# A change to a kernel

A Trainium2 kernel in raw Bass. Each change is traced through the code before it is run; then its result is given, and at the end why.

## The inputs

From the reference program:

~~~python
kernel_name = 'mk_gps_d1_gnn_r32_e59c22'
~~~

The reference program's inputs, by name, type and shape:

~~~text
x: float32 [50000, 256]
src: int32 [50000]
dst: int32 [50000]
edge_attr_64: float32 [50000, 64]
L0_gnn_W_edge: float32 [64, 64]
L0_gnn_W_n2m: float32 [128, 256]
L0_gnn_Wq: float32 [128, 128]
L0_gnn_bq: float32 [128]
L0_gnn_Wk: float32 [128, 128]
L0_gnn_bk: float32 [128]
L0_gnn_Wv: float32 [128, 128]
L0_gnn_bv: float32 [128]
L0_gnn_We: float32 [128, 64]
L0_gnn_Wskip: float32 [128, 128]
L0_gnn_bskip: float32 [128]
L0_gnn_Wbeta: float32 [1, 384]
L0_gnn_W_m2n: float32 [256, 128]
L0_mix_wq: float32 [256, 256]
L0_mix_bq: float32 [256]
L0_mix_wk: float32 [256, 256]
L0_mix_bk: float32 [256]
L0_mix_wv: float32 [256, 256]
L0_mix_bv: float32 [256]
L0_mix_wo: float32 [256, 256]
L0_mix_bo: float32 [256]
L0_ffn_weight: float32 [256, 256]
L0_ffn_bias: float32 [256]
~~~

## The kernel

This version passes the check below. Parts that the changes do not touch are left out, as marked.

~~~python
from contextlib import ExitStack
import concourse.bass as bass
from concourse import mybir
F32 = mybir.dt.float32
F32R = mybir.dt.float32r
BF16 = mybir.dt.bfloat16
I32 = mybir.dt.int32
ALU = mybir.AluOpType
ACT = mybir.ActivationFunctionType
AX_X = mybir.AxisListType.X
P = 128
N, D = 50000, 256
E, R = 50000, 64
C, H = 128, 4
HC = C // H
MH = 8
MC = D // MH
DC = D // P
T = 4
U = T * P
NU = -(-N // U)
LAST = N - U
DUP = (NU - 1) * U - LAST
EPS = 1e-5
BIG = 1e30
# ... lines 26 to 31 stand in the diff
assert N == E and C == P and NU <= P and DUP % T == 0
class Step:
    def __init__(self, i, k, total, cycle=2, apart=None):
        self.i, self.k, self.total, self.cycle, self.apart = i, k, total, cycle, apart
        self.j = cycle * i + k
        self.s = k % 2
        self.static = isinstance(i, int)
    def slot(self, n):
        return self.k % n
    def back(self, n):
        k = (self.k - n) % self.cycle
        return Step(self.i + (self.k - n - k) // self.cycle, k, self.total, self.cycle, self.apart)
    def ahead(self, n):
        return self.back(-n)
    def wait_count(self, eng, semaphore, value):
        wait = eng.wait_ge(semaphore, value)
        if self.apart is not None:
# ... lines 49 to 53 left out
    def wait(self, eng, semaphore, per_step=1):
        self.wait_count(eng, semaphore, (self.j + 1) * per_step)
    def wait_free(self, eng, semaphore, per_step=1, slots=2):
        if not self.static or self.j >= slots:
            self.wait_count(eng, semaphore, (self.j - slots + 1) * per_step)
# ... lines 59 to 77 left out
def unit_rows(dram, st):
    if st.last():
        return dram[LAST:LAST + U, :]
    if st.static:
        return dram[st.j * U:(st.j + 1) * U, :]
    return dram[bass.ds(st.j * U, U), :]
# ... lines 84 to 87 left out
def half_rows(dram, st):
    u = half_unit(st)
    if st.static:
        first = LAST if u == NU - 1 else u * U
        rows = dram[first:first + U, :]
    else:
        rows = dram[bass.ds(u * U, U), :]
    return rows.rearrange("(p h t) d -> h p t d", h=2, t=2)[st.s]
class Split:
    def __init__(self, t, name, shape):
        self.high, self.low = t.sb(name + "_high", shape, F32R), t.sb(name + "_low", shape, F32R)
    def fill(self, nc, dve, frm, semaphore, done):
        nc.vector.tensor_copy(self.high[:], frm).then_inc(semaphore, 1)
        dve.wait_ge(semaphore, done + 1)
        nc.vector.tensor_tensor(self.low[:], frm, self.high[:], ALU.subtract).then_inc(semaphore, 1)
def split_matmul(nc, out, lhs, rhs, cols, row, start, stop):
    nc.tensor.matmul(out, lhs.low[cols], rhs.high[row], start=start, stop=False)
    nc.tensor.matmul(out, lhs.high[cols], rhs.low[row], start=False, stop=False)
    return nc.tensor.matmul(out, lhs.high[cols], rhs.high[row], start=False, stop=stop)
class Tools:
# ... lines 108 to 110 left out
    def sb(self, name, shape, dt=F32):
        return self.ctx.enter_context(self.nc.sbuf_tensor(name, shape, dt))
    def psum(self, name, shape, dt=F32):
        return self.ctx.enter_context(self.nc.psum_tensor(name, shape, dt))
    def sem(self, name):
        semaphore = self.ctx.enter_context(self.nc.semaphore(name))
        self.numbers.append(semaphore.num)
        return semaphore
    def clear(self):
        numbers = sorted(self.numbers)
        firsts = [n for n in numbers if n - 1 not in numbers]
        lasts = [n for n in numbers if n + 1 not in numbers]
        with self.nc.Block() as block:
            @block.gpsimd
            def _(pool):
                for first, last in zip(firsts, lasts):
                    pool.sem_clear(range(first, last + 1))
    def sems(self, *names):
# ... lines 129 to 139 stand in the diff
        t = Tools(nc, ctx)
        n2m_nat = t.sb("n2m_nat", [P, D])
        kvqs_nat = t.sb("kvqs_nat", [P, 4, P])
        we_nat = t.sb("we_nat", [P, R])
        wedge_nat = t.sb("wedge_nat", [R, 2, R])
        m2n_nat = t.sb("m2n_nat", [P, DC, P])
        ffn_nat = t.sb("ffn_nat", [P, DC, D])
        ffn_mean = t.sb("ffn_mean", [P, DC])
        ffn_less = t.sb("ffn_less", [P, DC])
        ffn_mid = t.sb("ffn_mid", [P, DC, D])
        weT = t.sb("weT", [R, C])
        skipT = t.sb("skipT_nat", [P, C])
        mixq, mixk = t.sb("mixq_nat", [P, DC, D]), t.sb("mixk_nat", [P, DC, D])
        b_k = t.sb("b_k", [P, D])
        b_rows = t.sb("b_rows", [P, 3, D])
        b_first = t.sb("b_first", [P, 3, D])
        b_second = t.sb("b_second", [P, 3, D])
        b_high = t.sb("b_high", [P, 3, D], F32R)
        b_round = t.sb("b_round", [P, 3, D], F32R)
        b_low = t.sb("b_low", [P, 3, D])
        two_rows = t.sb("two_rows", [P, 1])
        wbeta = t.sb("wbeta", [P, 3, C])
        src_i = t.sb("src_i", [NU, U], I32)
        dst_i = t.sb("dst_i", [NU, U], I32)
        prev_i = t.sb("prev_i", [NU, 1], I32)
        next_i = t.sb("next_i", [NU, 1], I32)
        src_f = t.sb("src_f", [NU, U])
# ... lines 167 to 173 stand in the diff
        psA = t.psum("setup_psA", [P, 512])
        psB = t.psum("setup_psB", [P, 512])
        psC = t.psum("setup_psC", [P, 512])
        psD = t.psum("setup_psD", [P, 512])
        psE = t.psum("setup_psE", [P, 512])
        psF = t.psum("setup_psF", [P, 512])
        psG = t.psum("setup_psG", [P, 512])
        psH = t.psum("setup_psH", [P, 512])
        weights_in, index_in, edges_filled, const_set, const_done = t.sems(
            "weights_in", "index_in", "edges_filled", "const_set", "const_done")
        weights_turned, weT_ready, edgeT_ready, cols_turned, rows_turned = t.sems(
            "weights_turned", "weT_ready", "edgeT_ready", "cols_turned", "rows_turned")
        vec, dst_ready, rows_ready, parts = t.sems("setup_vec", "dst_ready", "rows_ready", "bias_parts")
        skip_nat, skip_done, edge_zero = t.sems("skip_turned", "skip_done", "edge_zero")
        sel_set, split, fills_set, edge_set, fills_out, n2m_copied, ffn_centred = t.sems(
            "sel_set", "weights_split", "fills_set", "edge_set", "fills_out", "n2m_copied", "ffn_centred")
        loads = [
            (n2m_nat[:], A["L0_gnn_W_n2m"]),
            (we_nat[:], A["L0_gnn_We"]),
            (wedge_nat[:, 0, :], A["L0_gnn_W_edge"]),
            (wedge_nat[:, 1, :], A["L0_gnn_W_edge"]),
            (m2n_nat[:], A["L0_gnn_W_m2n"].rearrange("(c p) m -> p c m", c=DC)),
            (ffn_nat[:], A["L0_ffn_weight"].rearrange("(c p) i -> p c i", c=DC)),
            (mixq[:], A["L0_mix_wq"].rearrange("(c p) o -> p c o", c=DC)),
            (mixk[:], A["L0_mix_wk"].rearrange("(c p) o -> p c o", c=DC)),
            (K.mixv[:], A["L0_mix_wv"].rearrange("(c p) o -> p c o", c=DC)),
            (K.mixo[:], A["L0_mix_wo"].rearrange("(c p) o -> p c o", c=DC)),
            (wbeta[:].rearrange("p a c -> p (a c)"), A["L0_gnn_Wbeta"].to_broadcast([P, 3 * C])),
        ]
        for n, w in enumerate(("Wk", "Wv", "Wq", "Wskip")):
# ... lines 204 to 212 left out
        src, dst = A["src"], A["dst"]
        index_loads = [
            (src_i[0:NU - 1, :], units(src)), (src_i[NU - 1:NU, :], row_of(src[LAST:N])),
            (dst_i[0:NU - 1, :], units(dst)), (dst_i[NU - 1:NU, :], row_of(dst[LAST:N])),
            (prev_i[1:NU - 1, :], dst[U - 1:(NU - 2) * U].rearrange("(u e) -> u e", e=1)[::U]),
            (prev_i[NU - 1:NU, :], row_of(dst[LAST - 1:LAST])),
            (next_i[0:NU - 1, :], dst[U:(NU - 1) * U + 1].rearrange("(u e) -> u e", e=1)[::U]),
        ]
        with nc.Block() as block:
            @block.sync
            def _(sp):
                sp.wait_ge(edges_filled, 2)
                for to, frm in index_loads:
                    sp.dma_start(to, frm, allow_slow_non_contiguous=True).then_inc(index_in, 16)
# ... lines 227 to 233 stand in the diff
            def _(pool):
                nc.gpsimd.memset(K.edgeT[:], 0.0).then_inc(edge_zero, 1)
                nc.gpsimd.memset(prev_i[:], -1).then_inc(edges_filled, 1)
                nc.gpsimd.memset(next_i[:], -1).then_inc(edges_filled, 1)
                nc.gpsimd.memset(K.ident[:], 1.0).then_inc(const_set, 1)
                nc.gpsimd.memset(K.head_mask[:], 1.0).then_inc(const_set, 1)
                nc.gpsimd.memset(sel_w[:], 0.0).then_inc(const_set, 1)
                nc.gpsimd.memset(sel_m[:], 1.0).then_inc(const_set, 1)
                nc.gpsimd.memset(K.not_done[:], 1.0).then_inc(const_set, 1)
                nc.gpsimd.memset(K.last_unit[:], 1.0).then_inc(const_set, 1)
                nc.gpsimd.memset(K.neg_half[:], -0.5).then_inc(const_set, 1)
                nc.gpsimd.memset(K.minus_one[:], -1.0).then_inc(const_set, 1)
                pool.wait_ge(const_set, 8)
                nc.gpsimd.affine_select(out=K.ident[:], in_=K.ident[:], compare_op=ALU.is_equal, fill=0.0,
                                        base=0, pattern=[[-1, P]], channel_multiplier=1).then_inc(const_done, 1)
                mask = K.head_mask[:].rearrange("p (g e) -> p g e", e=MC)
                nc.gpsimd.affine_select(out=mask, in_=mask, compare_op=ALU.is_ge, fill=0.0, base=0,
                                        pattern=[[-MC, P // MC], [0, MC]],
                                        channel_multiplier=1).then_inc(const_set, 1)
                pool.wait_ge(const_set, 9)
                nc.gpsimd.affine_select(out=mask, in_=mask, compare_op=ALU.is_ge, fill=0.0, base=MC - 1,
                                        pattern=[[MC, P // MC], [0, MC]],
                                        channel_multiplier=-1).then_inc(const_done, 1)
                sel = sel_w[:].rearrange("h (g c) -> h g c", c=HC)
                for part in range(3):
                    nc.gpsimd.affine_select(out=sel, in_=sel, compare_op=ALU.not_equal, fill=1.0, base=-part * H,
                                            pattern=[[-1, H], [0, HC]], channel_multiplier=1).then_inc(sel_set, 1)
# ... lines 261 to 267 stand in the diff
                pool.wait_ge(edge_set, 1)
                nc.gpsimd.iota(K.pos_cols[:, NU - 1, T:2 * T], [[P, T]], base=LAST, channel_multiplier=1)
                nc.gpsimd.affine_select(out=K.not_done[:], in_=K.not_done[:], compare_op=ALU.is_ge, fill=0.0,
                                        base=-(DUP // T), pattern=[[0, 1]],
                                        channel_multiplier=1).then_inc(const_done, 1)
                for col, op in ((0, ALU.is_equal), (1, ALU.not_equal)):
                    nc.gpsimd.affine_select(out=K.last_unit[:, col:col + 1], in_=K.last_unit[:, col:col + 1],
                                            compare_op=op, fill=0.0, base=-(NU - 1), pattern=[[0, 1]],
# ... lines 276 to 281 stand in the diff
                nc.vector.tensor_copy(dst_f[:, 0:1], prev_i[:])
                nc.vector.tensor_copy(dst_f[:, U + 1:U + 2], next_i[:]).then_inc(dst_ready, 1)
                dve.wait_ge(dst_ready, 1)
                nc.vector.tensor_tensor(K.same[:], dst_f[:, 1:U + 2], dst_f[:, 0:U + 1],
                                        ALU.is_equal).then_inc(vec, 1)
                dve.wait_ge(vec, 1)
                nc.vector.tensor_scalar(K.pen[:], K.same[:], -1.0, BIG, ALU.add, ALU.mult).then_inc(vec, 1)
                nc.vector.tensor_scalar(keep[:], K.same[:, 1:U + 1], float(NOWHERE), None,
                                        ALU.mult).then_inc(vec, 1)
                dve.wait_ge(vec, 3)
                nc.vector.tensor_tensor(row_f[:], keep[:], dst_f[:, 1:U + 1], ALU.add).then_inc(rows_ready, 1)
                dve.wait_ge(cols_turned, 3)
                for cols, ps in ((K.src_cols[:], psE), (K.dst_cols[:], psF), (K.pos_cols[:, :, 0:T], psG)):
                    nc.vector.tensor_copy(cols.rearrange("p u t -> p t u"),
# ... lines 296 to 342 left out
            def _(pe):
# ... lines 344 to 361 left out
                pe.wait_ge(ffn_centred, 2 + DC)
                for i in range(DC):
                    for o in range(DC):
                        mm = nc.tensor.transpose(psC[:, i * D + o * P:i * D + (o + 1) * P],
                                                 ffn_mid[:, o, i * P:(i + 1) * P], K.ident[:])
                mm.then_inc(weights_turned, 1)
                pe.wait_ge(weT_ready, 1)
                pe.wait_ge(skip_nat, 1)
                for c in range(DC):
                    mm = nc.tensor.matmul(psD[:, P + c * C:P + (c + 1) * C], n2m_nat[:, c * P:(c + 1) * P], skipT[:],
                                          start=True, stop=True)
                mm.then_inc(skip_done, 1)
                nc.tensor.matmul(psH[:, 0:C], wedge_nat[:].rearrange("p a r -> p (a r)"), weT[:], start=True, stop=True
# ... lines 375 to 380 stand in the diff
                nc.scalar.copy(K.n2mT[:].rearrange("p c m -> p (c m)"), psB[:, 0:D]).then_inc(n2m_copied, 1)
                act.wait_ge(edgeT_ready, 1)
                act.wait_ge(edge_zero, 1)
                for half in range(2):
                    rows = slice(half * R, (half + 1) * R)
                    nc.scalar.copy(K.edgeT[rows, half, :], psH[rows, 0:C])
        t.clear()
def row_of(v):
    return v.rearrange("(a n) -> a n", a=1)
def project(nc, A, K):
    with ExitStack() as ctx:
        t = Tools(nc, ctx)
        xt = [t.sb(f"pj_x{s}", [P, T, D]) for s in range(4)]
        xn = [t.sb(f"pj_xn{s}", [P, T, D]) for s in range(2)]
        bn = [t.sb(f"pj_bn{s}", [P, T, 6]) for s in range(2)]
        mv = [t.sb(f"pj_mv{s}", [P, T, 2]) for s in range(2)]
        ve = [t.sb(f"pj_ve{s}", [P, T]) for s in range(2)]
        mr = [t.sb(f"pj_mr{s}", [P, T, 2]) for s in range(2)]
# ... lines 399 to 405 stand in the diff
        x_in, tabs_out = t.slots("pj_x_in", 4), t.slots("pj_tabs_out")
        pos_out, pos_done = K.project_pos_out, t.sem("pj_pos_done")
        bn_done, mv_done, ve_done, pow_done, mr_done, xn_done, stat_done = t.sems(
            "pj_bn_done", "pj_mv_done", "pj_ve_done", "pj_pow_done", "pj_mr_done", "pj_xn_done", "pj_stat_done")
        T_done, T_copied, m_done, m_high, m_low, p_done, p_added = t.sems(
            "pj_T_done", "pj_T_copied", "pj_m_done", "pj_m_high", "pj_m_low", "pj_p_done", "pj_p_added")
        def tiles(dram, st):
            return unit_rows(dram, st).rearrange("(p t) d -> p t d", t=T)
        def kv_of(st):
            return pr[st.s][:, 0:2 * T * C].rearrange("p (t d) -> p t d", t=T)
        def q_of(st):
            return pr[st.s][:, 2 * T * C:3 * T * C].rearrange("p (t d) -> p t d", t=T)
        with nc.Block() as block:
            @block.sync
            def _(sp):
                def load(st):
                    st.wait_free(sp, xn_done, T, slots=4)
                    sp.dma_start(xt[st.slot(4)][:], tiles(A["x"], st)).then_inc(x_in[st.slot(4)], 16)
                def body(st):
# ... lines 425 to 428 left out
                        load(st.ahead(2))
                    done = st.back(5)
                    if done.valid():
                        done.wait(sp, p_added, T)
                        if done.last():
                            done.back(1).wait_dma(sp, tabs_out, 2)
                        sp.dma_start(tiles(K.kv_tab, done), kv_of(done)).then_inc(tabs_out[done.s], 16)
                        sp.dma_start(tiles(K.q_tab, done), q_of(done)).then_inc(tabs_out[done.s], 16)
                sweep(sp, NU, 6, 5, body, cycle=4, reach=2)
                for s in range(2):
                    sp.wait_ge(tabs_out[s], 16 * 2 * (NU // 2))
            @block.vector
            def _(dve):
# ... lines 442 to 448 stand in the diff
                            nc.vector.bn_stats(bn[st.s][:, n, :], xt[st.slot(4)][:, n, :]).then_inc(bn_done, 1)
                        st.wait_free(dve, mr_done)
                        for n in range(T):
                            dve.wait_ge(bn_done, st.j * T + n + 1).then_inc(K.dve_waits, 1)
                            nc.vector.bn_aggr(mv[st.s][:, n, :], bn[st.s][:, n, :]).then_inc(mv_done, 1)
                    mid = st.back(3)
                    if mid.valid():
                        mid.wait(dve, m_high)
                        mid.wait_free(dve, p_done, T)
                        nc.vector.tensor_tensor(mT[mid.s].low[:], psM[mid.s][:], mT[mid.s].high[:], ALU.subtract
                                                ).then_inc(m_low, 1)
                    done = st.back(4)
                    if done.valid():
                        done.wait_dma_free(dve, tabs_out, 2)
                        for n in range(0, T, 2):
                            dve.wait_ge(p_done, done.j * T + n + 2)
                            for to, lo, hi in ((kv_of(done), 0, 2 * C), (q_of(done), 2 * C, 3 * C)):
                                nc.vector.tensor_tensor(
                                    to[:, n:n + 2, :], psP[:, n:n + 2, lo:hi],
                                    K.b_kvqs[:, lo:hi].rearrange("p (a d) -> p a d", a=1).to_broadcast([P, 2, hi - lo]),
                                    ALU.add).then_inc(p_added, 1)
                    if st.valid():
                        st.wait(dve, pow_done)
                        st.wait_free(dve, stat_done)
                        st.wait_free(dve, xn_done, T)
# ... lines 474 to 479 stand in the diff
                def body(st):
                    if st.valid():
                        st.wait(pool, mv_done, T)
                        nc.gpsimd.tensor_scalar(ve[st.s][:], mv[st.s][:, :, 1], EPS, None, ALU.add).then_inc(ve_done, 1)
                        st.wait_free(pool, mr_done)
                        st.wait_free(pool, stat_done)
                        st.wait_free(pool, xn_done, T)
                        st.wait(pool, ve_done)
                        nc.gpsimd.tensor_tensor(mr[st.s][:, :, 0], ve[st.s][:], K.neg_half[:], ALU.pow
                                                ).then_inc(pow_done, 1)
                    kept = st.back(1)
                    if kept.valid():
                        kept.wait(pool, mr_done)
                        nc.gpsimd.tensor_copy(K.stat_at(kept.j), mr[kept.s][:].rearrange("p t a -> p (t a)")
                                              ).then_inc(stat_done, 1)
                    if st.valid():
# ... lines 496 to 502 stand in the diff
            @block.tensor
            def _(pe):
                def body(st):
                    if st.valid():
                        st.wait(pe, xn_done, T)
                        if not (st.static and st.j == 0):
                            pe.wait_ge(T_copied, st.j * DC)
                        for c in range(DC):
                            for n in range(T):
                                mm = nc.tensor.transpose(psT[c][:, n * P:(n + 1) * P],
                                                         xn[st.s][:, n, c * P:(c + 1) * P], K.ident[:])
                        mm.then_inc(T_done, 1)
                    mid = st.back(1)
# ... lines 516 to 533 left out
            def _(act):
                def normalise(st, lo, hi):
                    if lo == 0:
# ... lines 537 to 539 left out
                    for n in range(lo, hi):
# ... lines 541 to 563 left out
def attend(nc, A, K):
    with ExitStack() as ctx:
# ... lines 566 to 582 left out
        idx = [t.sb(f"at_idx{s}", [P, 2, T], I32) for s in range(6)]
# ... lines 584 to 592 left out
        skip_added = t.sem("at_skip_added")
# ... lines 594 to 599 left out
        def edge_tiles(dram, st):
            return unit_rows(dram, st).rearrange("(p t) d -> p t d", t=T)
        with nc.Block() as block:
            @block.sync
            def _(sp):
# ... lines 605 to 610 left out
                def body(st):
# ... lines 612 to 628 left out
                    if late.valid():
                        late.wait(sp, scT_copied)
                        rows = H * T
                        to = (K.score_tab[late.j * rows:(late.j + 1) * rows, :] if late.static else
                              K.score_tab[bass.ds(late.j * rows, rows), :])
# ... lines 634 to 640 left out
            def _(pool):
# ... lines 642 to 645 left out
                def gather(st):
                    st.wait(pool, idx_done)
                    st.wait_free(pool, kj_done, slots=6)
                    for n in range(T):
                        nc.gpsimd.indirect_dma_start(
                            out=kv[st.slot(6)][:, n, :], out_offset=None, in_=K.kv_tab[:, :],
                            in_offset=bass.IndirectOffsetOnAxis(ap=idx[st.slot(6)][:, 0, n:n + 1], axis=0),
                            ).then_inc(kv_in[st.slot(6)], 16)
                    st.wait_free(pool, prod_done, slots=6)
                    for n in range(T):
                        nc.gpsimd.indirect_dma_start(
                            out=qd[st.slot(6)][:, n, :], out_offset=None, in_=K.q_tab[:, :],
                            in_offset=bass.IndirectOffsetOnAxis(ap=idx[st.slot(6)][:, 1, n:n + 1], axis=0),
# ... lines 659 to 664 left out
            def _(dve):
                def index(st):
                    st.wait_dma_free(dve, kv_in, T)
                    st.wait_dma_free(dve, qd_in, T)
                    nc.vector.tensor_copy(idx[st.slot(6)][:, 0, :], K.cols_at(K.src_cols, st.j))
                    nc.vector.tensor_copy(idx[st.slot(6)][:, 1, :], K.cols_at(K.dst_cols, st.j)).then_inc(idx_done, 1)
# ... lines 671 to 1025 left out
                for d in range(DC):
                    ins = nc.vector.tensor_tensor(kvm[:, d, :], kvm[:, d, :], K.head_mask[:], ALU.mult)
                ins.then_inc(kvm_ready, 1)
                dve.wait_ge(ks_turned, 1)
                nc.vector.tensor_copy(K.ksum[:], psS[:].rearrange("p c d -> p (c d)"))
                dve.wait_ge(g_done, 1)
                K.G.fill(nc, dve, psG[:], vec, 1)
        t.clear()
def aggregate(nc, A, K):
    with ExitStack() as ctx:
        t = Tools(nc, ctx)
        vj = [t.sb(f"ag_vj{s}", [P, T, C]) for s in range(4)]
        wg = [t.sb(f"ag_wg{s}", [P, U], BF16) for s in range(4)]
        vT = [t.sb(f"ag_vT{s}", [P, U]) for s in range(2)]
# ... lines 1040 to 1046 stand in the diff
        psR = [t.psum(f"ag_psR{s}", [P, T, C]) for s in range(2)]
        vj_in, wg_in, rows_out = t.slots("ag_vj_in", 4), t.slots("ag_wg_in", 4), t.slots("ag_rows_out", 4)
        v_turned, v_copied, w_spread, msg_done, run_done, run_turned, rows_done, pos_done = t.sems(
            "ag_v_turned", "ag_v_copied", "ag_w_spread", "ag_msg_done", "ag_run_done", "ag_run_turned",
            "ag_rows_done", "ag_pos_done")
        pos_out, wg_zero = K.aggregate_pos_out, t.sem("ag_wg_zero")
        with nc.Block() as block:
            @block.sync
            def _(sp):
                sp.wait_ge(wg_zero, 4)
                def load(st):
                    st.wait_free(sp, v_turned, slots=4)
                    sp.dma_start(vj[st.slot(4)][:], unit_rows(K.vj_tab, st).rearrange("(p t) d -> p t d", t=T)
                                 ).then_inc(vj_in[st.slot(4)], 16)
                    st.wait_free(sp, w_spread, slots=4)
                    frm = (K.wgt_tab[st.j * WR:(st.j + 1) * WR, :] if st.static else
                           K.wgt_tab[bass.ds(st.j * WR, WR), :])
# ... lines 1064 to 1105 left out
            def _(act):
                def body(st):
                    if st.valid():
                        st.wait(act, v_turned)
                        st.wait_free(act, msg_done)
                        nc.scalar.copy(vT[st.s][:].rearrange("c (p t) -> c t p", t=T),
                                       psV[st.s][:].rearrange("c (t p) -> c t p", t=T)).then_inc(v_copied, 1)
                    late = st.back(3)
                    if late.valid():
                        late.wait(act, run_turned)
                        late.wait_dma_free(act, rows_out)
                        nc.scalar.copy(rows[late.slot(4)][:], psR[late.s][:]).then_inc(rows_done, 1)
                sweep(act, NU, 4, 3, body, cycle=4)
            @block.vector
# ... lines 1120 to 1126 stand in the diff
                        position(st.ahead(1))
                    if st.ahead(2).valid():
                        position(st.ahead(2))
                    mid = st.back(1)
                    if mid.valid():
                        mid.wait(dve, msg_done)
                        mid.wait_free(dve, run_turned, slots=4)
                        if mid.static and mid.j == 0:
                            first = 0.0
                        else:
                            dve.wait_ge(run_done, mid.j)
                            col = U - DUP if mid.last() else U
                            first = run[mid.back(1).slot(4)][:, col - 1:col]
                        nc.vector.tensor_tensor_scan(run[mid.slot(4)][:], psG[mid.s][:], msg[mid.s][:], first,
                                                     ALU.mult, ALU.add).then_inc(run_done, 1)
                    if st.valid():
                        st.wait(dve, v_copied)
# ... lines 1144 to 1149 stand in the diff
                for s in range(4):
                    nc.gpsimd.memset(wg[s][:], 0.0).then_inc(wg_zero, 1)
                def body(st):
# ... lines 1153 to 1159 stand in the diff
        t.clear()
def combine(nc, A, K):
    HT = 2
    with ExitStack() as ctx:
        t = Tools(nc, ctx)
        def two(name, shape, dt=F32):
            return [t.sb(f"cb_{name}{s}", shape, dt) for s in range(2)]
        def two_split(name, shape):
            return [Split(t, f"cb_{name}{s}", shape) for s in range(2)]
        xt = [t.sb(f"cb_x{s}", [P, HT, D]) for s in range(8)]
        ax = [t.sb(f"cb_ax{s}", [P, HT, 2, C]) for s in range(8)]
        mr, xn = two("mr", [P, HT * 2]), two("xn", [P, HT, D])
        xnT, qnT, xmT = [two_split(n, [P, DC, HT * P]) for n in ("xnT", "qnT", "xmT")]
        qnF = two("qnF", [P, DC, HT * P])
        ex, pk, qn = two("ex", [P, HT, D]), two("pk", [P, HT, D]), two("qn", [P, HT, D])
        nrm, rn = two("nrm", [P, HT, MH]), two("rn", [P, HT, MH])
        gp, gs, ge, beta = two("gp", [P, HT, 2 * C]), two("gs", [P, HT]), two("ge", [P, HT]), two("beta", [P, HT])
        dif, o = two("dif", [P, HT, C]), two("o", [P, HT, C])
        oT = two_split("oT", [P, HT * P])
        x1 = [t.sb(f"cb_x1{s}", [P, HT, D]) for s in range(4)]
        bn, mv, ve = two("bn", [P, HT, 6]), two("mv", [P, HT, 2]), two("ve", [P, HT])
        rs, xm, y = two("rs", [P, HT]), two("xm", [P, HT, D]), two("y", [P, HT, D])
        psT = t.psum("cb_psT", [P, DC, HT * P])
        psQ = [t.psum(f"cb_psQ{s}", [P, HT, D]) for s in range(2)]
        psN = t.psum("cb_psN", [P, DC, HT * P])
        psO = t.psum("cb_psO", [P, HT * P])
# ... lines 1186 to 1192 stand in the diff
                 "xm M Mh Ml Y y").split()
        S = {n: t.sem("cb_" + n) for n in names}
        with nc.Block() as block:
            @block.sync
            def _(sp):
                def load(st):
                    slot = st.slot(8)
                    st.wait_free(sp, S["x1"], slots=8)
                    sp.dma_start(xt[slot][:], half_rows(A["x"], st)).then_inc(x_in[slot], 16)
                    st.wait_free(sp, S["gs"], HT, slots=8)
                    st.wait_free(sp, S["o"], slots=8)
                    sp.dma_start(ax[slot][:, :, 1, :], half_rows(K.skip_tab, st)).then_inc(skip_in[slot], 16)
                    if st.s == 0:
# ... lines 1206 to 1212 stand in the diff
                        load(st.ahead(1))
                    if st.ahead(2).valid():
                        load(st.ahead(2))
                    done = st.back(8)
                    if done.valid():
                        done.wait(sp, S["y"])
                        if done.static and half_unit(done) == NU - 1:
                            done.back(1).wait_dma(sp, y_out)
                            done.back(2).wait_dma(sp, y_out)
                        sp.dma_start(half_rows(K.out, done), y[done.s][:]).then_inc(y_out[done.s], 16)
                sweep(sp, 2 * NU, 16, 8, body, cycle=8, apart=K.sp_waits)
                for s in range(2):
                    sp.wait_ge(y_out[s], 16 * NU)
            @block.gpsimd
            def _(pool):
                def gather(st):
                    unit_of(st).wait_dma(pool, edge_in)
                    for n in range(HT):
# ... lines 1231 to 1237 stand in the diff
                    if st.static and st.j == 0:
                        gather(st)
                    if st.ahead(1).valid():
                        st.ahead(1).wait_free(pool, S["gs"], HT, slots=8)
                        gather(st.ahead(1))
                    if d.valid():
                        d.wait(pool, S["ve"])
                        d.wait_free(pool, S["xm"], HT)
                        nc.gpsimd.tensor_tensor(rs[d.s][:], ve[d.s][:], K.neg_half[:, 0:HT], ALU.pow
                                                ).then_inc(S["rs"], 1)
                    if b.valid():
                        b.wait(pool, S["Nh"])
                        b.wait_free(pool, S["F"])
                        nc.gpsimd.tensor_tensor(qnT[b.s].low[:], qnF[b.s][:], qnT[b.s].high[:], ALU.subtract
# ... lines 1252 to 1266 left out
            def _(dve):
# ... lines 1268 to 1278 left out
                def body(st):
# ... lines 1280 to 1344 left out
                    if a.valid():
                        a.wait(dve, S["rn"])
                        a.wait_free(dve, S["N"])
# ... lines 1348 to 1358 left out
            def _(pe):
# ... lines 1360 to 1370 left out
                def body(st):
# ... lines 1372 to 1392 left out
                    if b.valid():
# ... lines 1394 to 1396 left out
                        turn(psN, qn[b.s], b).then_inc(S["N"], 1)
# ... lines 1398 to 1431 left out
            def _(act):
# ... lines 1433 to 1442 left out
                def body(st):
# ... lines 1444 to 1463 left out
                    if b.valid():
                        b.wait(act, S["N"])
# ... lines 1466 to 1485 left out
                            nc.scalar.activation(dif[c.s][:, n, :], dif[c.s][:, n, :], ACT.Copy,
                                                 scale=beta[c.s][:, n:n + 1]).then_inc(S["db"], 1)
                sweep(act, 2 * NU, 8, 6, body, cycle=8)
class Kept:
    def __init__(self, nc, ctx, out):
        t = Tools(nc, ctx)
        self.out = out
        self.pool_waits, self.dve_waits, self.pe_waits, self.sp_waits = t.sems(
            "pool_waits", "dve_waits", "pe_waits", "sp_waits")
        self.project_pos_out, self.aggregate_pos_out = t.slots("pj_pos_out", 4), t.slots("ag_pos_out", 4)
        self.kv_in, self.qd_in, self.agg_in = t.slots("at_kv_in", 6), t.slots("at_qd_in", 6), t.slots("cb_agg_in", 8)
        def dram(name, shape, dt=F32):
            return nc.dram_tensor(name, shape, dt).ap()
# ... lines 1499 to 1505 stand in the diff
        self.minus_one = t.sb("minus_one", [P, 1])
        self.head_mask = t.sb("head_mask", [P, P])
        self.sel_w = t.sb("sel_w", [P, C], BF16)
        self.sel_m = t.sb("sel_m", [P, C], BF16)
        self.not_done = t.sb("not_done", [P, 1])
        self.last_unit = t.sb("last_unit", [P, 2])
        self.mixv, self.mixo = [t.sb(n, [P, DC, D]) for n in ("mixv", "mixo")]
        self.mixq, self.mixks = Split(t, "mixq", [P, DC, D]), Split(t, "mixks", [P, DC, D + C])
        self.b_kvqs = t.sb("b_kvqs", [P, 4 * C])
        self.b_k1, self.b_v = [t.sb(n, [P, D]) for n in ("b_k1", "b_v")]
        self.b_parts = t.sb("b_parts", [P, 3, D], F32R)
        self.ones2 = t.sb("ones2", [P, P], F32R)
        self.kvqT = Split(t, "kvqT", [P, 3 * C])
# ... lines 1519 to 1523 left out
        self.src_cols, self.dst_cols = [t.sb(n, [P, NU, T], I32) for n in ("src_cols", "dst_cols")]
        self.pos_cols = t.sb("pos_cols", [P, NU, 2 * T], I32)
        self.same = t.sb("same", [NU, U + 1])
        self.pen = t.sb("pen", [NU, U + 1])
        self.stat = t.sb("stat", [P, NU, T * 2])
        self.M = t.sb("M", [P, DC, D + 1])
        self.G = Split(t, "G", [P, DC, D])
        self.ksum = t.sb("ksum", [P, D])
    def stat_at(self, j):
        if isinstance(j, int):
            return self.stat[:, j, :]
        return self.stat[:, bass.ds(j, 1), :].rearrange("p a b -> p (a b)")
    def stat_half(self, st):
        half = slice(st.s * T, (st.s + 1) * T)
# ... lines 1538 to 1547 stand in the diff
        K = Kept(nc, ctx, out)
        for stage in STAGES:
            stage(nc, A, K)
def kernel(**inputs):
    import numpy as _np
    import concourse.bacc as _bacc
    from concourse import mybir as _mybir
    from concourse.bass_utils import run_bass_kernel_spmd as _run
    nc = _bacc.Bacc("TRN2", target_bir_lowering=False, num_devices=1)
    arrays, args = {}, {}
    for name, a in inputs.items():
        a = _np.ascontiguousarray(a)
        arrays[f"in_{name}_dram"] = a
        args[name] = nc.dram_tensor(f"in_{name}_dram", a.shape, _mybir.dt.from_np(a.dtype), kind="ExternalInput").ap()
    out = nc.dram_tensor("out_0_dram", (N, D), F32, kind="ExternalOutput").ap()
# ... lines 1563 to 1565 left out
~~~

## The check

Each version is built for the chip and then run in the instruction-level simulator with its race detector on. The run must end, and the outputs must be finite and agree with the reference within bounds. A version can fail by a data race, a semaphore race, a deadlock, NaN or inf, wrong values, a read of memory that it has not written, or a refusal by the build. The simulator fills memory that was never written with NaN and refuses most reads of bytes that still belong to an earlier tile.

## Change 1, to the kernel above

~~~diff
--- before.py
+++ after.py
@@ -26,6 +26,7 @@
 SCALE = float(HC) ** -0.5
 WR = 3 * H + 1
 POS_ROWS = 125
+LINE = 16
 EARLY = 3
 NOWHERE = 1 << 20
 assert N % POS_ROWS == 0
@@ -129,11 +130,11 @@
         return [self.sem(n) for n in names]
     def slots(self, name, n=2):
         return [self.sem(f"{name}{s}") for s in range(n)]
-def scatter_positions(nc, K, pos, tiles, semaphore):
+def scatter_positions(nc, K, pos, number, tiles, semaphore):
     for n in tiles:
         nc.gpsimd.indirect_dma_start(
             out=K.pos_tab[:, :], out_offset=bass.IndirectOffsetOnAxis(ap=pos[:, n:n + 1], axis=0),
-            in_=pos[:, T + n:T + n + 1], in_offset=None, bounds_check=N - 1, oob_is_err=False,
+            in_=number[:, n, :], in_offset=None, bounds_check=N - 1, oob_is_err=False,
             ).then_inc(semaphore, 16)
 def setup(nc, A, K):
     with ExitStack() as ctx:
@@ -167,7 +168,7 @@
         dst_f = t.sb("dst_f", [NU, U + 2])
         row_f = t.sb("row_f", [NU, U])
         keep = t.sb("keep", [NU, U])
-        no_edge = t.sb("no_edge", [POS_ROWS, N // POS_ROWS], I32)
+        no_edge = t.sb("no_edge", [POS_ROWS, N // POS_ROWS * LINE], I32)
         zero_row = t.sb("zero_row", [1, C])
         sel_w = t.sb("sel_w_f", [P, C])
         sel_m = t.sb("sel_m_f", [P, C])
@@ -227,7 +228,6 @@
                 for to, frm in loads:
                     sp.dma_start(to, frm).then_inc(weights_in, 16)
                 sp.wait_ge(fills_set, 2)
-                sp.dma_start(K.pos_tab.rearrange("(p a) c -> p (a c)", p=POS_ROWS), no_edge[:]).then_inc(fills_out, 16)
                 sp.dma_start(K.run_tab[E:E + 1, :], zero_row[:]).then_inc(fills_out, 16)
                 sp.wait_ge(fills_out, 32)
             @block.gpsimd
@@ -261,7 +261,6 @@
                     pool.wait_ge(sel_set, part + 1)
                 nc.gpsimd.affine_select(out=sel_m[:], in_=sel_m[:], compare_op=ALU.is_equal, fill=0.0,
                                         base=-3 * H, pattern=[[0, C]], channel_multiplier=1).then_inc(sel_set, 1)
-                nc.gpsimd.memset(no_edge[:], E).then_inc(fills_set, 1)
                 nc.gpsimd.memset(zero_row[:], 0.0).then_inc(fills_set, 1)
                 nc.gpsimd.iota(K.pos_cols[:, :, T:2 * T], [[U, NU], [P, T]], base=0, channel_multiplier=1
                                ).then_inc(edge_set, 1)
@@ -276,6 +275,7 @@
                                             channel_multiplier=1).then_inc(const_done, 1)
             @block.vector
             def _(dve):
+                nc.vector.memset(no_edge[:], E).then_inc(fills_set, 1)
                 dve.wait_ge(index_in, 16 * len(index_loads))
                 nc.vector.tensor_copy(src_f[:], src_i[:])
                 nc.vector.tensor_copy(dst_f[:, 1:U + 1], dst_i[:])
@@ -375,6 +375,8 @@
                                  ).then_inc(edgeT_ready, 1)
             @block.scalar
             def _(act):
+                act.wait_ge(fills_set, 1)
+                act.dma_start(K.pos_tab.rearrange("(p a) c -> p (a c)", p=POS_ROWS), no_edge[:]).then_inc(fills_out, 16)
                 act.wait_ge(weights_turned, 1)
                 nc.scalar.copy(weT[:], psD[0:R, 0:C]).then_inc(weT_ready, 1)
                 act.wait_ge(weights_turned, 4)
@@ -399,7 +401,9 @@
         xnT = [t.sb(f"pj_xnT{s}", [P, DC, U]) for s in range(2)]
         mT = [Split(t, f"pj_mT{s}", [P, U]) for s in range(2)]
         pr = [t.sb(f"pj_pr{s}", [P, 3 * T * C]) for s in range(2)]
-        pos = [t.sb(f"pj_pos{s}", [P, 2 * T], I32) for s in range(4)]
+        pos = [t.sb(f"pj_pos{s}", [P, T], I32) for s in range(4)]
+        number = [t.sb(f"pj_number{s}", [P, T, LINE], I32) for s in range(4)]
+        number_clear = t.sem("pj_number_clear")
         psT = [t.psum(f"pj_psT{c}", [P, U]) for c in range(DC)]
         psM = [t.psum(f"pj_psM{s}", [P, U]) for s in range(2)]
         psP = t.psum("pj_psP", [P, T, 4 * C])
@@ -442,7 +446,9 @@
                 def body(st):
                     if st.valid():
                         st.wait_dma_free(dve, pos_out, EARLY)
-                        nc.vector.tensor_copy(pos[st.slot(4)][:], K.cols_at(K.pos_cols, st.j)).then_inc(pos_done, 1)
+                        nc.vector.tensor_copy(pos[st.slot(4)][:], K.cols_at(K.pos_cols, st.j, 0, T))
+                        nc.vector.tensor_copy(number[st.slot(4)][:, :, 0], K.cols_at(K.pos_cols, st.j, T, 2 * T)
+                                              ).then_inc(pos_done, 1)
                         st.wait_dma(dve, x_in)
                         st.wait_free(dve, mv_done, T)
                         for n in range(T):
@@ -474,6 +480,9 @@
                         nc.vector.scalar_tensor_tensor(out=mr[st.s][:, :, 1], in0=mv[st.s][:, :, 0], scalar=-1.0,
                                                        in1=mr[st.s][:, :, 0], op0=ALU.mult, op1=ALU.mult
                                                        ).then_inc(mr_done, 1)
+                for s in range(4):
+                    nc.vector.memset(number[s][:], 0).then_inc(number_clear, 1)
+                dve.wait_ge(number_clear, 4)
                 sweep(dve, NU, 6, 4, body, cycle=4)
             @block.gpsimd
             def _(pool):
@@ -496,7 +505,7 @@
                         st.wait(pool, pos_done)
                         if st.last():
                             st.back(1).wait_dma(pool, pos_out, EARLY)
-                        scatter_positions(nc, K, pos[st.slot(4)], range(EARLY), pos_out[st.slot(4)])
+                        scatter_positions(nc, K, pos[st.slot(4)], number[st.slot(4)], range(EARLY), pos_out[st.slot(4)])
                 sweep(pool, NU, 2, 1, body, cycle=4, apart=K.pool_waits)
                 for s in range(4):
                     pool.wait_ge(pos_out[s], 16 * EARLY * len(range(s, NU, 4)))
@@ -1040,7 +1049,9 @@
         msg = [t.sb(f"ag_msg{s}", [P, U]) for s in range(2)]
         run = [t.sb(f"ag_run{s}", [P, U]) for s in range(4)]
         rows = [t.sb(f"ag_rows{s}", [P, T, C]) for s in range(4)]
-        pos = [t.sb(f"ag_pos{s}", [P, 2 * T], I32) for s in range(4)]
+        pos = [t.sb(f"ag_pos{s}", [P, T], I32) for s in range(4)]
+        number = [t.sb(f"ag_number{s}", [P, T, LINE], I32) for s in range(4)]
+        number_clear = t.sem("ag_number_clear")
         psV = [t.psum(f"ag_psV{s}", [P, U]) for s in range(2)]
         psW = [t.psum(f"ag_psW{s}", [P, U]) for s in range(2)]
         psG = [t.psum(f"ag_psG{s}", [P, U]) for s in range(2)]
@@ -1120,7 +1131,9 @@
             def _(dve):
                 def position(st):
                     st.wait_dma_free(dve, pos_out, T - EARLY)
-                    nc.vector.tensor_copy(pos[st.slot(4)][:], K.cols_at(K.pos_cols, st.j)).then_inc(pos_done, 1)
+                    nc.vector.tensor_copy(pos[st.slot(4)][:], K.cols_at(K.pos_cols, st.j, 0, T))
+                    nc.vector.tensor_copy(number[st.slot(4)][:, :, 0], K.cols_at(K.pos_cols, st.j, T, 2 * T)
+                                          ).then_inc(pos_done, 1)
                 def body(st):
                     if st.static and st.j == 0:
                         position(st)
@@ -1144,6 +1157,9 @@
                         st.wait(dve, w_spread)
                         st.wait_free(dve, run_done)
                         nc.vector.tensor_tensor(msg[st.s][:], vT[st.s][:], psW[st.s][:], ALU.mult).then_inc(msg_done, 1)
+                for s in range(4):
+                    nc.vector.memset(number[s][:], 0).then_inc(number_clear, 1)
+                dve.wait_ge(number_clear, 4)
                 sweep(dve, NU, 4, 1, body, cycle=4)
             @block.gpsimd
             def _(pool):
@@ -1153,7 +1169,7 @@
                     st.wait(pool, pos_done)
                     if st.last():
                         st.back(1).wait_dma(pool, pos_out, T - EARLY)
-                    scatter_positions(nc, K, pos[st.slot(4)], range(EARLY, T), pos_out[st.slot(4)])
+                    scatter_positions(nc, K, pos[st.slot(4)], number[st.slot(4)], range(EARLY, T), pos_out[st.slot(4)])
                 sweep(pool, NU, 2, 0, body, cycle=4, apart=K.pool_waits)
                 for s in range(4):
                     pool.wait_ge(pos_out[s], 16 * (T - EARLY) * len(range(s, NU, 4)))
@@ -1186,7 +1202,7 @@
         psF = t.psum("cb_psF", [P, HT, D])
         psM = t.psum("cb_psM", [P, DC, HT * P])
         psY = t.psum("cb_psY", [P, HT, D])
-        last_edge = [t.sb(f"cb_last_edge{s}", [P, T], I32) for s in range(4)]
+        last_edge = [t.sb(f"cb_last_edge{s}", [P, T, LINE], I32) for s in range(4)]
         x_in, skip_in, agg_in = t.slots("cb_x_in", 8), t.slots("cb_skip_in", 8), K.agg_in
         edge_in, y_out = t.slots("cb_edge_in", 4), t.slots("cb_y_out")
         names = ("mr xn T Th Tl q ex phi pk nrm nre rn qn N Nc Nh Nl gs ge gb beta dif db o O Oh Ol F x1 bn mv ve rs "
@@ -1206,7 +1222,7 @@
                         for half in (0, 1):
                             st.ahead(half).wait_dma_free(sp, agg_in, HT)
                         sp.dma_start(last_edge[slot // 2][:], unit_rows(K.pos_tab, unit_of(st)).rearrange(
-                            "(p t) c -> p (t c)", t=T)).then_inc(edge_in[slot // 2], 16)
+                            "(p t) c -> p t c", t=T)).then_inc(edge_in[slot // 2], 16)
                 def body(st):
                     if st.static and st.j == 0:
                         load(st)
@@ -1231,7 +1247,7 @@
                         col = st.s * HT + n
                         nc.gpsimd.indirect_dma_start(
                             out=ax[st.slot(8)][:, n, 0, :], out_offset=None, in_=K.run_tab[:, :],
-                            in_offset=bass.IndirectOffsetOnAxis(ap=last_edge[st.slot(8) // 2][:, col:col + 1], axis=0),
+                            in_offset=bass.IndirectOffsetOnAxis(ap=last_edge[st.slot(8) // 2][:, col, 0:1], axis=0),
                             ).then_inc(agg_in[st.slot(8)], 16)
                 def body(st):
                     a, b, d = st.back(2), st.back(3), st.back(5)
@@ -1499,7 +1515,7 @@
         self.kv_tab, self.q_tab, self.skip_tab = dram("kv_tab", (N, 2 * C)), dram("q_tab", (N, C)), dram("skip_tab", (N, C))
         self.vj_tab = dram("vj_tab", (E, C))
         self.run_tab = dram("run_tab", (E + 1, C))
-        self.pos_tab = dram("pos_tab", (N, 1), I32)
+        self.pos_tab = dram("pos_tab", (N, LINE), I32)
         self.score_tab, self.wgt_tab = dram("score_tab", (NU * H * T, P)), dram("wgt_tab", (NU * WR, U), BF16)
         self.ident = t.sb("ident", [P, P])
         self.neg_half = t.sb("neg_half", [P, T])
@@ -1538,10 +1554,10 @@
         if st.static:
             return self.stat[:, half_unit(st), half]
         return self.stat[:, bass.ds(half_unit(st), 1), half].rearrange("p a b -> p (a b)")
-    def cols_at(self, cols, j):
+    def cols_at(self, cols, j, lo=0, hi=None):
         if isinstance(j, int):
-            return cols[:, j, :]
-        return cols[:, bass.ds(j, 1), :].rearrange("p a b -> p (a b)")
+            return cols[:, j, lo:hi]
+        return cols[:, bass.ds(j, 1), lo:hi].rearrange("p a b -> p (a b)")
 STAGES = [setup, project, attend, softmax, readout, aggregate, combine]
 def build(nc, A, out):
     with ExitStack() as ctx:
~~~

### Trace

1. The hunks, in diff order.
 - `LINE = 16` is new. `scatter_positions` takes `number` and sends `number[:, n, :]`.
 - Setup: `no_edge` becomes [125, 400*16] I32. Its memset moves from gpsimd to the head of the vector block. Its DMA into `pos_tab` moves from sync to scalar, behind `act.wait_ge(fills_set, 1)`.
 - Project: `pos` shrinks to [P, T]; `number` x4 [P, T, 16] and `pj_number_clear` are new. There are two copies per step, four memsets before `sweep`, and a new scatter argument.
 - Aggregate: the same, with `ag_number_clear`.
 - Combine: `last_edge` becomes [P, T, 16], its load keeps `p t c`, and the offset is `last_edge[..][:, col, 0:1]`.
 - Kept: `pos_tab` becomes (N, 16), and `cols_at` gains `lo, hi`.

2. Shapes of the fill. N // POS_ROWS = 50000 / 125 = 400, so `no_edge` has 6400 int32 per partition. `pos_tab` seen as `(p a) c -> p (a c)` with p=125 is [125, 400*16], also 6400. The value E = 50000 is below 2^24, so a Vector memset writes it exactly. Every column of `pos_tab` gets E, so no later read meets an unwritten word. This closes.

3. Space in setup. `no_edge` goes from 1600 to 25600 bytes per partition. The printed setup tiles add to about 74.5 KB with it, and the printed Kept tiles to roughly 48 KB. A few Kept lines are left out, but about 85 KB stay free below the 208 KiB limit. Project and aggregate grow by about 1 KB each (4*256 bytes, less the smaller `pos`), and combine by 4*240 = 960 bytes. No total comes near the limit.

4. Who increments `fills_set` now? In the old code both increments were on the pool queue: the memset of `no_edge`, then that of `zero_row`; sync waited for 2, the total. Now the increments are:
 - vector: `nc.vector.memset(no_edge[:], E).then_inc(fills_set, 1)`, the first instruction of its block;
 - pool: `nc.gpsimd.memset(zero_row[:], 0.0).then_inc(fills_set, 1)`, after the constants and the selects.
 The waits are `sp.wait_ge(fills_set, 2)` and the new `act.wait_ge(fills_set, 1)`.
 Sync's wait needs both, so it is sound: 1 + 1 = 2 in either order, and then `zero_row` is written.

5. Does scalar's wait for 1 name the vector memset? Value 1 is reached by whichever increment lands first. If the vector memset finishes first, `no_edge` is complete. If pool's `zero_row` memset finishes first, the count is 1 as well, and `act.dma_start(K.pos_tab..., no_edge[:])` reads `no_edge` while vector is still filling it. Something would have to order pool's increment after vector's. Pool's queue ahead of `zero_row` waits on `const_set` (8 and 9) and `sel_set`; these are increments of pool's own memsets and affine selects. No printed pool wait before that memset names a vector semaphore. Vector's memset has no wait in front of it, and the engines run independently by the Trainium skill's big-picture page. Nothing orders the two increments.

6. Does timing rescue it? The vector memset takes one cycle per element, 6400 cycles at 0.96 GHz, about 6.7 us, by the VectorE page. Pool meanwhile runs nine or more memsets and several affine selects before `zero_row`. Vector may well be first, but that is duration and not an order. Even then, pool's increment is not ordered with scalar's wait for 1. Two different increments can meet the wait, which is a semaphore race by its form. The unordered read of `no_edge` is its consequence.

7. Completion of the fill. `fills_out` gets 16 from scalar's DMA and 16 from sync's `run_tab` DMA; `sp.wait_ge(fills_out, 32)` is the sum of both. Both full counts are needed, so the fill has landed before the setup block ends and project scatters. Neither DMA waits on the other, so there is no cycle. The two memsets have no unmet input either: vector's is first, and pool's follows its own chain.

8. Two copies with one increment. In project, `pos` is copied without an increment, then `number[..][:, :, 0]` with `.then_inc(pos_done, 1)`. Could pool see a stale `pos`? The PSUM page states that the VectorE queue is strict FIFO, and the first copy is ahead of the second on it. Both copies read `pos_cols` and neither reads the other's output, so no read-after-write arises between them. Pool's `st.wait(pool, pos_done)` covers both.

9. `number` itself. Four memsets increment `number_clear` to 4, and `dve.wait_ge(number_clear, 4)` stands before `sweep`, so the first column copy follows a full clear. Columns 1 to 15 stay 0 and the scatter of 16 words reads written bytes. Reuse: step 0 takes slot 0 and step 4 takes it again behind `wait_dma_free(dve, pos_out, ...)`, which waits for the scatters that read both `pos` and `number` of that slot. The last step, j = 97, is in slot 1. Project's tail is left out, so its clearing of semaphores cannot be read there; the verdict does not rest on it.

10. `cols_at`. For static j, `cols[:, j, 0:4]` is [P, 4], and `cols[:, j, 4:8]` matches `number[:, :, 0]`, which is [P, 4] with step 16. For dynamic j, `ds(j, 1)` followed by merging a size-1 dim gives [P, 4]. With the defaults, `lo:hi` is the whole row, so `src_cols` and `dst_cols` are unchanged.

11. Scatter and readback. The target `pos_tab[:, :]` has rows of 16 and the source row is [P, 16], so sizes agree; NOWHERE indices exceed N-1 and are dropped. Combine loads [512, 16] as [P, 4, 16] and takes column 0 of `col`, an [P, 1] int32 offset. That column holds the edge number or E, as before, and `run_tab[E]` is the zero row.

12. Weighing. The line layout, the copies and the readback are sound on what is printed. The one fault is `act.wait_ge(fills_set, 1)` against increments from vector and pool that nothing orders. It is present on every schedule as a wait that either increment can meet, and arises in the first stage. The read of a half-filled `no_edge` is possible only if pool is first, so a plain data race ranks second. The forecast is a semaphore race in setup.

Verdict before the run: it fails with a semaphore race (chance of passing: 6 in 100).

### Result

The version failed with a semaphore race.

~~~text
SemaphoreRace: Activation (I-232) waits for semaphore $151 fills_set >= 1, which can be met by DVE (I-127) (incremented it to 1) and also by Pool (I-118) (incremented it to 2): on hardware the wait may pass after either.
~~~

## Trying a fix

Step 5 found it: Activation I-232 is `act.wait_ge(fills_set, 1)`, DVE I-127 the `no_edge` memset (count 1), Pool I-118 the `zero_row` memset (count 2). The fill needs a semaphore only Vector increments; sync's wait then counts Pool's memset alone.

~~~diff
--- before.py
+++ after.py
@@ -186,5 +186,5 @@
             "weights_turned", "weT_ready", "edgeT_ready", "cols_turned", "rows_turned")
         vec, dst_ready, rows_ready, parts = t.sems("setup_vec", "dst_ready", "rows_ready", "bias_parts")
-        skip_nat, skip_done, edge_zero = t.sems("skip_turned", "skip_done", "edge_zero")
+        skip_nat, skip_done, edge_zero, no_edge_set = t.sems("skip_turned", "skip_done", "edge_zero", "no_edge_set")
         sel_set, split, fills_set, edge_set, fills_out, n2m_copied, ffn_centred = t.sems(
             "sel_set", "weights_split", "fills_set", "edge_set", "fills_out", "n2m_copied", "ffn_centred")
@@ -228,5 +228,5 @@
                 for to, frm in loads:
                     sp.dma_start(to, frm).then_inc(weights_in, 16)
-                sp.wait_ge(fills_set, 2)
+                sp.wait_ge(fills_set, 1)
                 sp.dma_start(K.run_tab[E:E + 1, :], zero_row[:]).then_inc(fills_out, 16)
                 sp.wait_ge(fills_out, 32)
@@ -276,5 +276,5 @@
             @block.vector
             def _(dve):
-                nc.vector.memset(no_edge[:], E).then_inc(fills_set, 1)
+                nc.vector.memset(no_edge[:], E).then_inc(no_edge_set, 1)
                 dve.wait_ge(index_in, 16 * len(index_loads))
                 nc.vector.tensor_copy(src_f[:], src_i[:])
@@ -376,5 +376,5 @@
             @block.scalar
             def _(act):
-                act.wait_ge(fills_set, 1)
+                act.wait_ge(no_edge_set, 1)
                 act.dma_start(K.pos_tab.rearrange("(p a) c -> p (a c)", p=POS_ROWS), no_edge[:]).then_inc(fills_out, 16)
                 act.wait_ge(weights_turned, 1)
~~~

Each wait for 1 now has exactly one increment that can meet it: Vector's for scalar, Pool's for sync. `fills_out` still totals 32, and its only printed wait asks for both DMAs. One more semaphore is taken and `t.clear()` clears it with the others. The remaining risk is a later fault hidden by this early stop, in the 16-word scatters, their slot reuse or the readback; the printed counts there agree. Chance of passing: 88 in 100.

The patched version passed the check.

The run confirms that one semaphore per producer removes the reported race, and it shows no further fault; the patched version was not run on a chip. The patch cures the fault: scalar's wait now follows Vector's memset alone. It gives up nothing of the change and costs one semaphore, and sync's `run_tab` DMA no longer waits for Vector. No other printed place needs mending.

## Why change 1 failed

The deciding rule is the message's: a wait must not be one that either of two unordered increments can meet.

In the passing kernel both increments were Pool's, and sync waited for 2, the total, before both fill DMAs.

A chip could be harmed. The Trainium skill's architecture page has engines synchronize only through semaphores, so a Pool increment landing first would let the DMA copy a half-filled `no_edge` into `pos_tab`. How often that happens is not run.

The trace in hindsight. Step 5 decided it. Step 6 rightly refused to let the 6.7 us estimate count as an order. The message settles that doubt: DVE did come first in the simulator, and the wait was still refused.

The "about 85 KB stay free" of step 3 cannot be checked exactly: the printed tiles are 74,532 bytes in setup and 47,344 in Kept, which leaves about 91,000 of about 212,800 bytes before the left-out lines. Its conclusion stands.

Steps 8 to 11 found the copies, the slots and the readback sound, and the patched version, which keeps them all, passed. Step 9 set aside project's left-out tail, and the verdict did not rest on it.

To carry over. When an increment of a shared semaphore moves to another engine, or a wait below the total is added, check every such wait: only the increments it is meant to count may be able to meet it, whatever the expected durations. Any other increment is safe if it is ordered after the wait, or after the increments that the wait counts.
